# A change to a kernel

A Trainium2 kernel in raw Bass. Each change is traced through the code before it is run; then its result is given, and at the end why.

## The inputs

From the reference program:

~~~python
kernel_name = 'mk_conv_seq_d2_conv_nchw512_r4_c5bf84'
~~~

The reference program's inputs, by name, type and shape:

~~~text
x: float32 [8, 128, 32, 32]
L0_conv_ln1_g: float32 [128]
L0_conv_ln1_b: float32 [128]
L0_conv_in_w: float32 [384, 128]
L0_conv_in_b: float32 [384]
L0_conv_out_w: float32 [128, 128]
L0_conv_out_b: float32 [128]
L0_conv_ln2_g: float32 [128]
L0_conv_ln2_b: float32 [128]
L0_conv_fc1_w: float32 [256, 128]
L0_conv_fc1_b: float32 [256]
L0_conv_fc2_w: float32 [128, 256]
L0_conv_fc2_b: float32 [128]
L1_conv_wq: float32 [64, 128]
L1_conv_bq: float32 [64]
L1_conv_wk: float32 [64, 128]
L1_conv_bk: float32 [64]
L1_conv_wv: float32 [64, 128]
L1_conv_bv: float32 [64]
L1_conv_wo: float32 [128, 64]
L1_conv_bo: float32 [128]
~~~

## The kernel

This version passes the check below. Parts that the changes do not touch are left out, as marked.

~~~python
from contextlib import ExitStack
import concourse.bass as bass
from concourse import mybir
F32 = mybir.dt.float32
F32R = mybir.dt.float32r
BF16 = mybir.dt.bfloat16
ACT = mybir.ActivationFunctionType
ALU = mybir.AluOpType
AXIS_X = mybir.AxisListType.X
IMAGES, C, SIDE = 8, 128, 32
WIN = 8
KEYS = WIN * WIN
TOKENS = SIDE * SIDE
HALF = TOKENS // 2
WH = HALF // KEYS
PAIRS = WH // 2
HEADS, DH = 8, 16
QUADS = 4
HIDDEN = 256
E = 64
EPS = 1e-5
SCORE_SCALE = DH ** -0.5
VB = DH + 1
Q_, K_, O_, F1_, F2_ = 0, 1, 2, 3, 5
class Loop:
    def __init__(self, eng, i):
        self.eng, self.i, self.kept = eng, i, {}
    def number(self, a, b):
        if isinstance(self.i, int):
            return a * self.i + b
        if (a, b) not in self.kept:
            self.kept[a, b] = self.eng.snap(self.i * a + b)
        return self.kept[a, b]
    def half(self, c):
        return Half(self, c)
    def halves(self, c):
        both = self.number(2, 2 * c + 2)
        return both + 1 if isinstance(self.i, int) and self.i + c == IMAGES - 1 else both
    def image(self, c, times=1):
        return self.number(times, times * (c + 1))
    def follows(self, c):
        return not isinstance(self.i, int) or self.i + c >= 0
class Half:
    tiles, cols, early = range(4), slice(0, HALF), False
    def __init__(self, loop, c):
        self.loop, self.c, self.par = loop, c, c % 2
    def n(self, back=0, times=1):
        return self.loop.number(2 * times, times * (self.c - back + 1))
    def of_parity(self, back=0, times=1):
        return self.loop.number(times, times * ((self.c - back) // 2 + 1))
    def follows(self, back):
        return not isinstance(self.loop.i, int) or 2 * self.loop.i + self.c - back >= 0
class Part(Half):
    def __init__(self, loop, part):
        super().__init__(loop, 1)
        self.part, self.early = part, part == 0
        self.tiles, self.cols = range(2 * part, 2 * part + 2), slice(part * HALF // 2, (part + 1) * HALF // 2)
    def n(self, back=0, times=1):
        return times * (2 * IMAGES - back + (0 if back else self.part))
def build(nc, x, ln1_g, ln1_b, in_w, in_b, out_w, out_b, ln2_g, ln2_b, fc1_w, fc1_b, fc2_w, fc2_b,
          wq, bq, wk, bk, wv, bv, wo, bo, out):
    ctx = ExitStack()
    with ctx:
        def sb(name, shape, dt=F32):
            return ctx.enter_context(nc.sbuf_tensor(name, shape, dt))
        def sem(name):
            return ctx.enter_context(nc.semaphore(name))
        def sems(name, n):
            return [sem(f"{name}{k}") for k in range(n)]
# ... lines 70 to 139 left out
        def bank(name, dt=F32):
            return ctx.enter_context(nc.psum_tensor(name, [128, 512], dt))
# ... lines 142 to 179 left out
        QKV_W_LOADS, W_LOADS = 4, 16
        def col(k, n=1, rows=128):
            return cols[0:rows, k:k + n]
        def in_windows(half, v):
            return half.rearrange("p (v win row c) -> p v win row c", v=2, win=4, row=WIN)[:, v]
        def in_rows(half, v):
            return half.rearrange("p (v row win c) -> p v win row c", v=2, row=WIN, win=4)[:, v]
        def c_banks(h):
            return p_a if h.early else p_c
        def images(eng, prologue, step_even, step_odd, epilogue):
            prologue(Loop(eng, 0))
            first, last = Loop(eng, 0), Loop(eng, IMAGES - 1)
            step_even(first, more=True, c=False)
            step_odd(first, more=True, d=False)
            with eng.Fori(1, IMAGES - 1) as i:
                body = Loop(eng, i)
                step_even(body, more=True, c=True)
                step_odd(body, more=True, d=True)
            step_even(last, more=False, c=True)
            step_odd(last, more=False, d=True)
            epilogue(last)
        block = ctx.enter_context(nc.Block())
        @block.sync
        def _(sp):
            def load(dst, src, done=w_dma):
                sp.dma_start(dst, src).then_inc(done, 16)
            def column(v, n=1):
                return v.rearrange("(n p) -> p n", n=n)
            x_rows = x.rearrange("b c (h row) win -> b h c (row win)", h=2)
            def load_x(h):
                src = x_rows[h.loop.number(1, h.c // 2), h.par]
                if h.follows(2):
                    sp.wait_ge(xT_ready, h.n(2))
                if h.follows(2):
                    sp.wait_ge(x_res_set, h.n(2))
                sp.dma_start(x_in[:, h.par, :], src).then_inc(x_dma[h.par], 16)
            first = Loop(sp, 0)
            load_x(first.half(0))
            load(in_w_rows[:], in_w.rearrange("(n p) c -> p n c", n=3), qkv_w_dma)
            with nc.allow_non_contiguous_dma(reason="biases and gains, one element per partition"):
                load(col(B1), column(ln1_b), qkv_w_dma)
                load(col(G1), column(ln1_g), qkv_w_dma)
# ... lines 222 to 229 left out
            load(wq_rows[:], wq)
            with nc.allow_non_contiguous_dma(reason="biases and gains, one element per partition"):
                for k, v, n in ((OUTB, out_b, 1), (G2, ln2_g, 1), (B2, ln2_b, 1), (FC1B, fc1_b, 2), (FC2B, fc2_b, 1),
                                (BO, bo, 1)):
# ... lines 234 to 237 left out
            def spread_q(h):
                sp.wait_ge(q_high, h.n())
                if h.follows(2):
                    sp.wait_ge(scoreT_ready[PAIRS - 1], h.n(2))
                for j in range(QUADS):
                    head_pair = slice(32 * j, 32 * j + 32)
                    sp.dma_start(qd_h[head_pair, h.par, j, :].bitcast(F32), q_h[head_pair, :].bitcast(F32)).then_inc(q_high_dma, 16)
                sp.wait_ge(q_low, h.n())
                for j in range(QUADS):
                    head_pair = slice(32 * j, 32 * j + 32)
                    sp.dma_start(qd_l[head_pair, h.par, j, :].bitcast(F32), q_l[head_pair, :].bitcast(F32)).then_inc(q_low_dma, 16)
            def spread_v(h):
                sp.wait_ge(v_kept, h.n())
                if h.follows(2):
                    sp.wait_ge(attn_ready[PAIRS - 1], h.n(2))
                slot = vd[:, h.par].rearrange("row (p win) a d j -> row p win a (d j)", win=2)
                for a in range(2):
                    for win in range(2):
                        sp.dma_start(slot[64 * a:64 * a + 64, :, win, a, 0:KEYS],
                                     v_tok[64 * win:64 * win + 64, :, 64 * a:64 * a + 64]).then_inc(v_dma, 16)
            def store(loop, c):
                for half in range(2):
                    dst = out.rearrange("b c (h row) win -> b h c (row win)", h=2)[loop.number(1, c), half]
                    sp.wait_ge(fin_kept[half], loop.image(c))
                    sp.dma_start(dst, out_sb[:, half, :]).then_inc(out_dma[half], 16)
            def prologue(loop):
                sp.wait_ge(q_zero_set[0], 2)
                spread_q(loop.half(0))
                sp.wait_ge(v_const_set, 5)
                spread_v(loop.half(0))
                sp.wait_ge(q_zero_set[1], 2)
            def step_even(loop, more, c):
                if more:
                    load_x(loop.half(2))
                spread_q(loop.half(1))
                spread_v(loop.half(1))
            def step_odd(loop, more, d):
                if more:
                    load_x(loop.half(3))
                    spread_q(loop.half(2))
                    spread_v(loop.half(2))
                if d:
                    store(loop, -1)
            def epilogue(loop):
                store(loop, 0)
                for half in range(2):
                    sp.wait_ge(out_dma[half], 16 * IMAGES)
            images(sp, prologue, step_even, step_odd, epilogue)
        @block.gpsimd
        def _(pool):
            pool.memset(ident[:], 0.0).then_inc(ident_set, 1)
            pool.wait_ge(ident_set, 1)
            pool.affine_select(out=ident[:], in_=ident[:], compare_op=ALU.not_equal, fill=1.0, base=0,
                               pattern=[[-1, 128]], channel_multiplier=1).then_inc(ident_set, 1)
            pool.wait_ge(ident_set, 2)
            pool.tensor_scalar(neg_ident[:], ident[:], -1.0, None, ALU.mult).then_inc(const_ready, 1)
            pool.memset(minus_half[:], -0.5).then_inc(const_ready, 1)
            pool.memset(vd[:], 0.0).then_inc(v_const_set, 1)
            pool.wait_ge(v_const_set, 1)
            for a in range(2):
                for s in range(2):
                    pool.memset(vd[64 * a:64 * a + 64, s, :, a, DH, :], 1.0).then_inc(v_const_set, 1)
            pool.wait_ge(v_const_set, 5)
            def waited():
                pool.sem_inc(pool_waits, 1)
            def residual(h):
                pool.wait_ge(x_dma[h.par], h.of_parity(times=16))
                if h.follows(2):
                    pool.wait_ge(y1_ready, h.n(2))
                waited()
                for v in range(2):
                    last = pool.tensor_scalar(in_windows(x_res[:, h.par, :], v), in_rows(x_in[:, h.par, :], v),
                                              out_b2[:, 0:1], None, ALU.add)
                last.then_inc(x_res_set, 1)
            def rstd(h, mv, mv_set, var_set, out_, out_set, read):
                pool.wait_ge(mv_set, h.n())
                if h.follows(1):
                    pool.wait_ge(read, h.n(1))
                waited()
                tiles = slice(h.tiles[0], h.tiles[-1] + 1)
                pool.tensor_scalar(out_[:, tiles], mv[:, tiles, 1], EPS, None, ALU.add).then_inc(var_set, 1)
                pool.wait_ge(var_set, h.n())
                pool.tensor_tensor(out_[:, tiles], out_[:, tiles], minus_half[:, tiles], ALU.pow).then_inc(out_set, 1)
            def k_low_block(h):
                if h.follows(2):
                    pool.wait_ge(scoreT_ready[PAIRS - 1], h.n(2))
                pool.wait_ge(k_low, h.n())
                waited()
                pool.tensor_scalar(kd_l[:, h.par, :, 0, :], k_l[:].bitcast(F32).rearrange("p (win k) -> p win k", k=KEYS),
                                   head_a[:, 0:1], None, ALU.mult).then_inc(kd_low[0], 1)
            def hidden_low(h, t):
                pool.wait_ge(hid_high[t], h.n())
                pool.wait_ge(hid_full[t], h.n())
                if h.follows(1):
                    pool.wait_ge(fc2_ready, h.n(1))
                pool.tensor_tensor(hid_l[:, t], hid[:, t], hid_h[:, t].bitcast(F32), ALU.subtract).then_inc(hid_low[t], 1)
            def y2_low_part(h):
                pool.wait_ge(y2_high, h.n())
                pool.tensor_tensor(y2_l[:, h.par, h.cols], y2[:, h.cols], y2_h[:, h.par, h.cols].bitcast(F32), ALU.subtract).then_inc(y2_low, 1)
            def rstd1_of(h):
                rstd(h, mv1, ln1_mv, ln1_var, rstd1, ln1_rstd, xn_tok_set)
            def rstd2_of(h):
                rstd(h, mv2, ln2_mv, ln2_var, rstd2, ln2_rstd, yn_tok_set)
            def prologue(loop):
                rstd1_of(loop.half(0))
                pool.memset(qd_h[:, 1].bitcast(F32), 0.0).then_inc(q_zero_set[1], 1)
                pool.memset(qd_l[:, 1].bitcast(F32), 0.0).then_inc(q_zero_set[1], 1)
                k_low_block(loop.half(0))
                rstd1_of(loop.half(1))
                pool.wait_ge(ob_kept, 1)
                residual(loop.half(0))
            def step(loop, b, with_a, with_next, with_c, with_tail):
                a, next_a, c, tail = loop.half(b.c + 1), loop.half(b.c + 2), loop.half(b.c - 1), loop.half(b.c - 2)
                if with_tail:
                    y2_low_part(tail)
                if with_c:
                    rstd2_of(c)
                if with_a:
                    residual(a)
                    k_low_block(a)
                if with_next:
                    rstd1_of(next_a)
                if with_c:
                    hidden_low(c, 0)
                    hidden_low(c, 1)
            def step_even(loop, more, c):
                step(loop, loop.half(0), True, more, c, c)
            def step_odd(loop, more, d):
                step(loop, loop.half(1), more, more, True, d)
            def epilogue(loop):
                early, late = Part(loop, 0), Part(loop, 1)
                rstd2_of(early)
                y2_low_part(loop.half(0))
                rstd2_of(late)
                y2_low_part(early)
                y2_low_part(late)
            images(pool, prologue, step_even, step_odd, epilogue)
        @block.tensor
        def _(pe):
            def three_passes(dst, blocks, moving):
                passes = [(weight, moving_part) for (b_h, b_l), (m_h, m_l) in zip(blocks, moving)
                          for weight, moving_part in ((b_h, m_h), (b_h, m_l), (b_l, m_h))]
                for k, (weight, moving_part) in enumerate(passes):
                    last = pe.matmul(dst, weight, moving_part, start=k == 0, stop=k == len(passes) - 1)
                return last
            def weights(b):
                return wh[:, b, :], wl[:, b, :]
            def load_qkv_weights():
                pe.wait_ge(qkv_w_dma, 16 * QKV_W_LOADS)
                for k in range(3):
                    last = pe.transpose(p_score[:, C * k:C * k + C], in_w_rows[:, k, :], ident[:])
                last.then_inc(wT_ready, 1)
                pe.wait_ge(wT_kept, 1)
                for k in range(3):
                    last = pe.matmul(p_d[:, k:k + 1], wT[:, k, :], col(B1), start=True, stop=True)
                last.then_inc(bias_ready, 1)
            def load_weights():
                pe.wait_ge(w_dma, 16 * W_LOADS)
                blocks = [out_w_rows[:]] + [fc1_rows[:, k, :] for k in range(2)] + \
                         [fc2_rows[:, 0:C], fc2_rows[:, C:2 * C]] + [kv_rows[:]]
                for k, weight in enumerate(blocks):
                    pe.transpose(p_c[k // 4][:, C * (k % 4):C * (k % 4) + C], weight, ident[:])
                pe.transpose(p_c[1][0:E, 2 * C:3 * C], wo_rows[:], ident[:]).then_inc(wT_ready, 1)
            def load_biases():
                pe.wait_ge(wT_kept, 2)
                pe.wait_ge(bias_kept, 1)
                for k in range(2):
                    pe.matmul(p_d[:, 3 + k:4 + k], wT[:, 4 + k, :], col(B2), start=True, stop=True)
                pe.matmul(p_d[:, 8:9], wT[:, 3, :], qkv_b[:, 2:3], start=True, stop=True).then_inc(bias_ready, 1)
            def a_transpose(h):
                pe.wait_ge(x_dma[h.par], h.of_parity(times=16))
                if h.follows(1):
                    pe.wait_ge(v_kept, h.n(1))
                for t in range(4):
                    last = pe.transpose(p_a[0][:, C * t:C * t + C], x_in[:, h.par, C * t:C * t + C], ident[:])
                last.then_inc(xT_ready, 1)
            def a_back(h):
                pe.wait_ge(xn_tok_set, h.n())
                if h.follows(1):
                    pe.wait_ge(k_high, h.n(1))
                if h.follows(1):
                    pe.wait_ge(k_low, h.n(1))
                for t in range(4):
                    last = pe.transpose(p_a[1][:, C * t:C * t + C], xn_tok[:, t, :], ident[:])
                last.then_inc(xnT_ready, 1)
            def a_q(h):
                pe.wait_ge(xn_high, h.n())
                pe.wait_ge(xn_low, h.n())
                three_passes(p_a[0][:], [weights(Q_)], [(xn_h[:], xn_l[:])]).then_inc(q_ready, 1)
            def a_k(h):
                pe.wait_ge(xn_full, h.n())
                three_passes(p_a[1][:], [weights(K_)], [(xn_h[:], xn_l[:])]).then_inc(k_ready, 1)
            def a_v(h):
                pe.wait_ge(q_high, h.n())
                pe.wait_ge(q_low, h.n())
                for p in range(PAIRS):
                    last = pe.matmul(p_a[0][:, C * p:C * p + C], xn[:, C * p:C * p + C], wv_cols[:],
                                     start=True, stop=True)
                last.then_inc(v_ready, 1)
            def b_score(h, p):
# ... lines 438 to 445 left out
                for j in range(QUADS):
                    for win, rows in ((1, 2 * KEYS), (0, KEYS)):
                        last = pe.matmul(p_score[0:rows, 2 * KEYS * j:2 * KEYS * (j + 1)],
                                         qd_h[:, h.par, j, 2 * KEYS * p:2 * KEYS * p + rows],
                                         kd_h[:, h.par, 2 * p + win], start=True, stop=True)
                last.then_inc(score_ready[p], 1)
            def b_scoreT(h, p):
                pe.wait_ge(max_wide_ready[p], h.n())
                if p == 0:
                    pe.wait_ge(q_low_dma, h.n(times=16 * QUADS))
                    pe.wait_ge(kd_low[0], h.n())
                    pe.wait_ge(kd_low[1], h.n())
                    if h.follows(1):
                        pe.wait_ge(probs_ready[PAIRS - 1], h.n(1))
                else:
                    pe.wait_ge(probs_ready[p - 1], h.n())
                dst = p_scoreT[:].rearrange("row (win j q) -> row win j q", win=2, j=QUADS)
                for j in range(QUADS):
                    pe.matmul(dst[:, :, j, :], max_wide[:, p % 2, 2 * j:2 * j + 2, :],
                              neg_ident[:], start=j == 0, stop=False, skip_group_check=True)
                for win in range(2):
                    window = 2 * p + win
                    for k, (kd, qd) in enumerate(((kd_h, qd_h), (kd_h, qd_l), (kd_l, qd_h))):
                        last = pe.matmul(dst[:, win], kd[:, h.par, window], qd[:, h.par, :, KEYS * window:KEYS * (window + 1)],
                                         start=False, stop=win == 1 and k == 2, skip_group_check=True)
                last.then_inc(scoreT_ready[p], 1)
            def b_attn(h, p):
                pe.wait_ge(probs_ready[p], h.n())
                if p == 0:
                    pe.wait_ge(v_dma, h.n(times=16 * 4))
                    if h.follows(1):
                        pe.wait_ge(o_tok_ready[PAIRS - 1], h.n(1))
                else:
                    pe.wait_ge(o_tok_ready[p - 1], h.n())
                for win in range(2):
                    for j in range(QUADS):
                        last = pe.matmul(p_attn[64 * win:64 * win + 64, 2 * VB * j:2 * VB * (j + 1)],
                                         probs[:, p % 2, win, j, :],
                                         vd[:, h.par, 2 * p + win, :, :, j].rearrange("row a d -> row (a d)"),
                                         start=True, stop=True)
                last.then_inc(attn_ready[p], 1)
            def c_transpose(h):
                pe.wait_ge(o_tok_ready[h.tiles[-1]], h.loop.half(h.c).n())
                if h.early:
                    pe.wait_ge(v_kept, 2 * IMAGES)
                    pe.wait_ge(k_low, 2 * IMAGES)
                elif h.follows(1):
                    pe.wait_ge(hid_high[0], h.n(1))
                    pe.wait_ge(hid_full[0], h.n(1))
                for t in h.tiles:
                    last = pe.transpose(c_banks(h)[0][:, C * t:C * t + C], o_tok[:, t, :], ident[:])
                last.then_inc(oT_ready, 1)
            def c_project(h):
                pe.wait_ge(o_high, h.n())
                pe.wait_ge(o_low, h.n())
                pe.wait_ge(w_ready, 2)
                three_passes(c_banks(h)[0][:, h.cols], [weights(O_)], [(o_h[:, h.cols], o_l[:, h.cols])]).then_inc(proj_ready, 1)
            def c_yT(h):
                pe.wait_ge(y1_ready, h.n())
                for t in h.tiles:
                    last = pe.transpose(c_banks(h)[0][:, C * t:C * t + C], y1[:, h.par, C * t:C * t + C], ident[:])
                last.then_inc(yT_ready, 1)
            def c_back(h):
                pe.wait_ge(yn_tok_set, h.n())
                for t in h.tiles:
                    last = pe.transpose(c_banks(h)[0][:, C * t:C * t + C], yn_tok[:, t, :], ident[:])
                last.then_inc(ynT_ready, 1)
            def c_fc1(h, t):
                pe.wait_ge(yn_high, h.n())
                pe.wait_ge(yn_low, h.n())
                if t == 1:
                    if h.follows(1):
                        pe.wait_ge(kv_kept, h.n(1))
                three_passes(c_banks(h)[t][:, h.cols], [weights(F1_ + t)], [(yn_h[:, h.cols], yn_l[:, h.cols])]
                             ).then_inc(fc1_ready[t], 1)
            def c_fc2(h):
                pe.wait_ge(hid_high[0], h.n())
                pe.wait_ge(hid_low[0], h.n())
                pe.wait_ge(hid_high[1], h.n())
                pe.wait_ge(hid_low[1], h.n())
                three_passes(c_banks(h)[1][:, h.cols], [weights(F2_), weights(F2_ + 1)],
                             [(hid_h[:, t, h.cols], hid_l[:, t, h.cols]) for t in range(2)]).then_inc(fc2_ready, 1)
            def c_kv(h):
                pe.wait_ge(y2_ready, h.n())
                for t in h.tiles:
                    last = pe.matmul(c_banks(h)[1][:, C * t:C * t + C], y2[:, C * t:C * t + C], wT[:, 8, :],
                                     start=True, stop=True)
                last.then_inc(kv_ready, 1)
            def d_kvT(loop, c):
                pe.wait_ge(kv_kept, loop.halves(c))
                if loop.follows(c - 1):
                    pe.wait_ge(fin_kept[1], loop.image(c - 1))
                for n in range(8):
                    tile = kv_tok[:, n // 4, n % 4]
                    last = pe.matmul(p_d[0:E, 0:E], tile[:, E:2 * E], tile[:, 0:E], start=n == 0, stop=n == 7)
                last.then_inc(kvT_ready, 1)
            def d_bT(loop, c):
                pe.wait_ge(kvT_kept, loop.image(c))
                pe.sem_inc(pe_waits, 1)
                pe.matmul(p_d[0:E, 0:C], kvT[:], wT[0:E, 9, :], start=True, stop=True).then_inc(bT_ready, 1)
            def d_mT(loop, c):
                pe.wait_ge(bT_kept, loop.image(c))
                pe.matmul(p_d[:, 0:C], wq_rows[:], bT[:], start=True, stop=True)
                pe.matmul(p_d[:, C:C + 1], bT[:], col(BQ, rows=E), start=True, stop=True).then_inc(mT_ready, 1)
            def d_final(loop, c, half, dst):
                if half == 0:
                    pe.wait_ge(m_high, loop.image(c))
                    pe.wait_ge(m_low, loop.image(c))
                    pe.wait_ge(d_kept, loop.image(c))
                    pe.wait_ge(y2_low, loop.halves(c))
                elif dst is p_d:
                    pe.wait_ge(fin_kept[0], loop.image(c))
                three_passes(dst[:], [(m_h[:], m_l[:])], [(y2_h[:, half], y2_l[:, half])]).then_inc(fin_ready[half], 1)
            def prologue(loop):
                a = loop.half(0)
                pe.wait_ge(ident_set, 2)
                a_transpose(a)
                load_qkv_weights()
                a_back(a)
                pe.wait_ge(w_ready, 1)
                a_q(a)
                a_k(a)
                a_v(a)
                load_weights()
                a_transpose(loop.half(1))
                load_biases()
                pe.wait_ge(const_ready, 4)
            def step(loop, b, with_a, with_next, with_c, with_tail, with_d, with_last=False):
                a, next_a, c, tail = loop.half(b.c + 1), loop.half(b.c + 2), loop.half(b.c - 1), loop.half(b.c - 2)
                b_score(b, 0)
                if with_c:
                    c_transpose(c)
                if with_a:
                    a_back(a)
                b_score(b, 1)
                b_scoreT(b, 0)
                if with_c:
                    c_project(c)
                b_score(b, 2)
                if with_tail:
                    c_fc2(tail)
                b_attn(b, 0)
                if with_c:
                    c_yT(c)
                if with_a:
                    a_q(a)
                if with_tail:
                    c_kv(tail)
                b_scoreT(b, 1)
                b_score(b, 3)
                if with_d:
                    d_kvT(loop, -1)
                if with_a:
                    a_k(a)
                b_attn(b, 1)
                if with_a:
                    a_v(a)
                if with_d:
                    d_bT(loop, -1)
                b_scoreT(b, 2)
                if with_c:
                    c_back(c)
                if with_d:
                    d_mT(loop, -1)
                if with_next:
                    a_transpose(next_a)
                if with_last:
                    c_transpose(Part(loop, 0))
                b_attn(b, 2)
                if with_d:
                    d_final(loop, -1, 0, p_d)
                b_scoreT(b, 3)
                if with_last:
                    c_project(Part(loop, 0))
                if with_c:
                    c_fc1(c, 0)
                    c_fc1(c, 1)
                if with_d:
                    d_final(loop, -1, 1, p_d)
                b_attn(b, 3)
            def step_even(loop, more, c):
                step(loop, loop.half(0), True, more, c, c, False)
            def step_odd(loop, more, d):
                step(loop, loop.half(1), more, more, True, d, d, not more)
            def epilogue(loop):
                early, late = Part(loop, 0), Part(loop, 1)
                c_yT(early)
                c_transpose(late)
                c_fc2(loop.half(0))
                c_project(late)
                c_kv(loop.half(0))
                c_back(early)
                c_yT(late)
                c_fc1(early, 0)
                c_fc1(early, 1)
                c_back(late)
                c_fc2(early)
                c_fc1(late, 0)
                c_fc1(late, 1)
                c_kv(early)
                c_fc2(late)
                c_kv(late)
                d_kvT(loop, 0)
                d_bT(loop, 0)
                d_mT(loop, 0)
                d_final(loop, 0, 0, p_d)
                pe.wait_ge(v_kept, 2 * IMAGES)
                d_final(loop, 0, 1, p_a[0])
            images(pe, prologue, step_even, step_odd, epilogue)
        @block.scalar
        def _(act):
            def load_exp_table(h):
                if h.follows(1):
                    act.wait_ge(exp_table, h.n(1))
                act.activation(table_sink[:, 0:1], ident[:, 0:1], ACT.Exp).then_inc(exp_table, 1)
            def load_silu_table(h):
                if h.follows(1):
                    act.wait_ge(silu_table, h.n(1))
                act.activation(table_sink[:, 1:2], ident[:, 0:1], ACT.Silu).then_inc(silu_table, 1)
            def a_xn(h):
                act.wait_ge(xnT_ready, h.n())
                if h.follows(1):
                    act.wait_ge(q_ready, h.n(1))
                if h.follows(1):
                    act.wait_ge(v_ready, h.n(1))
                for dst, done in ((xn_h, xn_high), (xn, xn_full)):
                    for v in range(2):
                        last = act.activation(in_windows(dst[:], v), in_rows(p_a[1][:], v), ACT.Copy)
                    last.then_inc(done, 1)
            def a_q(h):
                act.wait_ge(q_ready, h.n())
                if h.follows(1):
                    act.wait_ge(q_high_dma, h.n(1, times=16 * QUADS))
                act.activation(q_h[:], p_a[0][:], ACT.Identity, bias=qkv_b[:, 0:1]).then_inc(q_high, 1)
            def a_k(h):
                act.wait_ge(k_ready, h.n())
                if h.follows(1):
                    act.wait_ge(kd_high[0], h.n(1))
                if h.follows(1):
                    act.wait_ge(kd_high[1], h.n(1))
                act.activation(k_h[:], p_a[1][:], ACT.Identity, bias=qkv_b[:, 1:2]).then_inc(k_high, 1)
            def a_k_block(h, a):
                if h.follows(2):
                    act.wait_ge(scoreT_ready[PAIRS - 1], h.n(2))
                act.wait_ge(k_high, h.n())
                act.activation(kd_h[:, h.par, :, a, :], k_h[:].bitcast(F32).rearrange("p (win k) -> p win k", k=KEYS),
                               ACT.Copy, scale=head_a[:, a:a + 1]).then_inc(kd_high[a], 1)
            def a_k_low_block(h):
                if h.follows(2):
                    act.wait_ge(scoreT_ready[PAIRS - 1], h.n(2))
                act.wait_ge(k_low, h.n())
                act.activation(kd_l[:, h.par, :, 1, :], k_l[:].bitcast(F32).rearrange("p (win k) -> p win k", k=KEYS),
                               ACT.Copy, scale=head_a[:, 1:2]).then_inc(kd_low[1], 1)
            def a_v(h):
                act.wait_ge(v_ready, h.n())
                if h.follows(1):
                    act.wait_ge(v_dma, h.n(1, times=16 * 4))
                act.activation(v_tok[:], p_a[0][:], ACT.Copy).then_inc(v_kept, 1)
            def b_exp(h, p):
                act.wait_ge(scoreT_ready[p], h.n())
                if p < 2:
                    if h.follows(1):
                        act.wait_ge(attn_ready[p + 2], h.n(1))
                else:
                    act.wait_ge(attn_ready[p - 2], h.n())
                act.activation(probs[:, p % 2], p_scoreT[:].rearrange("row (win j q) -> row win j q", win=2, j=QUADS),
                               ACT.Exp, scale=SCORE_SCALE).then_inc(probs_ready[p], 1)
            def b_widen(h, p):
                act.wait_ge(max_ready[p], h.n())
                act.wait_ge(scoreT_ready[p - 2], h.n())
                act.activation(max_wide[:, p % 2], row_max[:, p % 2].unsqueeze(2).to_broadcast([128, HEADS, KEYS]),
                               ACT.Copy).then_inc(max_wide_ready[p], 1)
            def c_y2(h):
                act.wait_ge(y2_ready, h.n())
                if h.follows(2):
                    act.wait_ge(fin_ready[h.par], h.of_parity(2))
                act.activation(y2_h[:, h.par, h.cols], y2[:, h.cols], ACT.Copy).then_inc(y2_high, 1)
            def c_o(h):
                act.wait_ge(oT_ready, h.n())
                if h.follows(1):
                    act.wait_ge(proj_ready, h.n(1))
                act.activation(o_h[:, h.cols], c_banks(h)[0][:, h.cols], ACT.Copy).then_inc(o_high, 1)
            def c_yn(h):
                act.wait_ge(ynT_ready, h.n())
                if h.follows(1):
                    act.wait_ge(fc1_ready[1], h.n(1))
                act.activation(yn_h[:, h.cols], c_banks(h)[0][:, h.cols], ACT.Copy).then_inc(yn_high, 1)
            def c_silu(h, t):
                act.wait_ge(fc1_ready[t], h.n())
                if h.follows(1):
                    act.wait_ge(fc2_ready, h.n(1))
                if h.follows(1):
                    act.wait_ge(hid_low[t], h.n(1))
                act.activation(hid_h[:, t, h.cols], c_banks(h)[t][:, h.cols], ACT.Silu, bias=fc1_b2[:, t:t + 1]
                               ).then_inc(hid_high[t], 1)
                act.activation(hid[:, t, h.cols], c_banks(h)[t][:, h.cols], ACT.Silu, bias=fc1_b2[:, t:t + 1]
                               ).then_inc(hid_full[t], 1)
            def d_out(loop, c, half):
                act.wait_ge(fin_ready[half], loop.image(c))
                if loop.follows(c - 1):
                    act.wait_ge(out_dma[half], loop.image(c - 1, times=16))
                for v in range(2):
                    last = act.activation(in_rows(out_sb[:, half, :], v), in_windows(p_d[:], v), ACT.Identity,
                                          bias=d_col[:, 0:1])
                last.then_inc(fin_kept[half], 1)
            def prologue(loop):
                a = loop.half(0)
                act.wait_ge(ident_set, 2)
                act.activation(table_sink[:, 2:3], ident[:, 0:1], ACT.Exp)
                act.wait_ge(const_ready, 4)
                act.wait_ge(bias_kept, 1)
                a_xn(a)
                a_q(a)
                a_k(a)
                a_k_block(a, 0)
                a_k_block(a, 1)
                a_k_low_block(a)
                a_v(a)
            def step(loop, b, with_a, with_next, with_c, with_tail, with_d, with_last=False):
                a, next_a, c, tail = loop.half(b.c + 1), loop.half(b.c + 2), loop.half(b.c - 1), loop.half(b.c - 2)
                load_exp_table(b)
                if with_a:
                    a_xn(a)
                b_exp(b, 0)
                b_widen(b, 2)
                if with_tail:
                    c_y2(tail)
                if with_a:
                    a_q(a)
                b_exp(b, 1)
                if with_a:
                    a_k(a)
                    a_k_block(a, 0)
                    a_v(a)
                b_widen(b, 3)
                b_exp(b, 2)
                if with_c:
                    c_yn(c)
                if with_last:
                    c_o(Part(loop, 0))
                if with_a:
                    a_k_block(a, 1)
                if with_d:
                    d_out(loop, -1, 0)
                if with_a:
                    a_k_low_block(a)
                b_exp(b, 3)
                load_silu_table(b)
                if with_c:
                    c_silu(c, 0)
                    c_silu(c, 1)
                if not with_last:
                    c_o(b)
                if with_d:
                    d_out(loop, -1, 1)
            def step_even(loop, more, c):
                step(loop, loop.half(0), True, more, c, c, False)
            def step_odd(loop, more, d):
                step(loop, loop.half(1), more, more, True, d, d, not more)
            def epilogue(loop):
                early, late = Part(loop, 0), Part(loop, 1)
                c_o(late)
                c_y2(loop.half(0))
                c_yn(early)
                c_silu(early, 0)
                c_silu(early, 1)
                c_yn(late)
                c_y2(early)
                c_silu(late, 0)
                c_silu(late, 1)
                c_y2(late)
                d_out(loop, 0, 0)
            images(act, prologue, step_even, step_odd, epilogue)
        @block.vector
        def _(dve):
            dve.memset(qd_h[:, 0].bitcast(F32), 0.0).then_inc(q_zero_set[0], 1)
            dve.memset(qd_l[:, 0].bitcast(F32), 0.0).then_inc(q_zero_set[0], 1)
            dve.wait_ge(ident_set, 2)
            heads = ident[:].rearrange("p (j a d) -> p a j d", j=QUADS, a=2)
            for a in range(2):
                dve.tensor_reduce(head_a[:, a:a + 1], heads[:, a], mybir.AxisListType.XY, ALU.add).then_inc(const_ready, 1)
            def load_qkv_weights():
                dve.wait_ge(wT_ready, 1)
                dve.tensor_copy(wT[:, 0:3, :], p_score[:, 0:3 * C]).then_inc(wT_kept, 1)
                dve.wait_ge(wT_kept, 1)
                dve.tensor_scalar(w_full[:, Q_:K_ + 1, :], wT[:, 0:2, :], col(G1), None, ALU.mult)
                dve.tensor_scalar(wv_cols[:].rearrange("p (a d j) -> p a d j", a=2, d=DH),
                                  wT[:, 2, :].rearrange("p (j a d) -> p a d j", j=QUADS, a=2), col(G1), None, ALU.mult
                                  ).then_inc(w_scaled, 1)
                dve.wait_ge(w_scaled, 1)
                dve.tensor_copy(wh[:, 0:2], w_full[:, 0:2]).then_inc(w_high, 1)
                dve.wait_ge(w_high, 1)
                dve.tensor_tensor(wl[:, 0:2], w_full[:, 0:2], wh[:, 0:2].bitcast(F32), ALU.subtract).then_inc(w_ready, 1)
                dve.wait_ge(bias_ready, 1)
                dve.tensor_tensor(qkv_b[:], p_d[:, 0:3], col(INB, 3), ALU.add).then_inc(bias_kept, 1)
            def load_weights():
                dve.wait_ge(wT_ready, 2)
                dve.tensor_copy(wT[:, 3:7, :], p_c[0][:])
                dve.tensor_copy(wT[0:E, 9, :], p_c[1][0:E, 2 * C:3 * C])
                dve.tensor_copy(wT[:, 7:9, :], p_c[1][:, 0:2 * C]).then_inc(wT_kept, 1)
            def load_biases():
                dve.wait_ge(bias_ready, 2)
                dve.tensor_tensor(fc1_b2[:], p_d[:, 3:5], col(FC1B, 2), ALU.add)
                dve.tensor_tensor(out_b2[:], p_d[:, 8:9], col(OUTB), ALU.add).then_inc(ob_kept, 1)
            def split_weights():
                dve.wait_ge(wT_kept, 2)
                dve.tensor_copy(w_full[:, O_, :], wT[:, 3, :])
                dve.tensor_scalar(w_full[:, F1_:F1_ + 2, :], wT[:, 4:6, :], col(G2), None, ALU.mult)
                dve.tensor_copy(w_full[:, F2_:F2_ + 2, :], wT[:, 6:8, :]).then_inc(w_scaled, 1)
                dve.wait_ge(w_scaled, 2)
                dve.tensor_copy(wh[:, 2:7], w_full[:, 2:7]).then_inc(w_high, 1)
                dve.wait_ge(w_high, 2)
                dve.tensor_tensor(wl[:, 2:7], w_full[:, 2:7], wh[:, 2:7].bitcast(F32), ALU.subtract).then_inc(w_ready, 1)
            def statistics(h, src, ready, stats, stats_set, mv, mv_set, read):
                dve.wait_ge(ready, h.n())
                for t in h.tiles:
                    last = dve.bn_stats(stats[:, t, :], src[:, C * t:C * t + C])
                last.then_inc(stats_set, 1)
                if h.follows(1):
                    dve.wait_ge(read, h.n(1))
                dve.wait_ge(stats_set, h.n())
                dve.sem_inc(dve_waits, 1)
                for t in h.tiles:
                    last = dve.bn_aggr(mv[:, t, :], stats[:, t, :])
                last.then_inc(mv_set, 1)
            def normalise(h, dst, src, mv, rstd, rstd_set, done, read):
                dve.wait_ge(rstd_set, h.n())
                if h.follows(1):
                    dve.wait_ge(read, h.n(1))
                for t in h.tiles:
                    last = dve.tensor_scalar(dst[:, t, :], src[:, C * t:C * t + C], mv[:, t, 0:1], rstd[:, t:t + 1],
                                             ALU.subtract, ALU.mult)
                last.then_inc(done, 1)
            def a_stats(h):
                statistics(h, p_a[0], xT_ready, stats1, ln1_stats, mv1, ln1_mv, xn_tok_set)
            def a_norm(h):
                normalise(h, xn_tok, p_a[0], mv1, rstd1, ln1_rstd, xn_tok_set, xnT_ready)
            def a_xn(h):
                dve.wait_ge(xn_full, h.n())
                if h.follows(1):
                    dve.wait_ge(k_ready, h.n(1))
                for v in range(2):
                    last = dve.tensor_tensor(in_windows(xn_l[:], v), in_rows(p_a[1][:], v),
                                             in_windows(xn_h[:].bitcast(F32), v), ALU.subtract)
                last.then_inc(xn_low, 1)
            def a_q(h):
                dve.wait_ge(q_high, h.n())
                if h.follows(1):
                    dve.wait_ge(q_low_dma, h.n(1, times=16 * QUADS))
                dve.scalar_tensor_tensor(q_l[:], p_a[0][:], qkv_b[:, 0:1], q_h[:].bitcast(F32),
                                         ALU.add, ALU.subtract).then_inc(q_low, 1)
            def a_k(h):
                dve.wait_ge(k_high, h.n())
                if h.follows(1):
                    dve.wait_ge(kd_low[0], h.n(1))
                if h.follows(1):
                    dve.wait_ge(kd_low[1], h.n(1))
                dve.scalar_tensor_tensor(k_l[:], p_a[1][:], qkv_b[:, 1:2], k_h[:].bitcast(F32),
                                         ALU.add, ALU.subtract).then_inc(k_low, 1)
            def b_max(h, p):
                dve.wait_ge(score_ready[p], h.n())
                if p < 2:
                    if h.follows(1):
                        dve.wait_ge(max_wide_ready[p + 2], h.n(1))
                else:
                    dve.wait_ge(max_wide_ready[p - 2], h.n())
                dve.tensor_reduce(row_max[:, p % 2], p_score[:].rearrange("row (h k) -> row h k", h=HEADS), AXIS_X, ALU.max
                                  ).then_inc(max_ready[p], 1)
            def b_widen_first(h, p):
                dve.wait_ge(max_ready[p], h.n())
                if h.follows(1):
                    dve.wait_ge(scoreT_ready[p + 2], h.n(1))
                dve.tensor_copy(max_wide[:, p], row_max[:, p].unsqueeze(2).to_broadcast([128, HEADS, KEYS])
                                ).then_inc(max_wide_ready[p], 1)
            def b_norm(h, p):
                dve.wait_ge(attn_ready[p], h.n())
                if p == 0:
                    if h.follows(1):
                        dve.wait_ge(oT_ready, h.n(1))
                heads = p_attn[:, 0:HEADS * VB].rearrange("row (h d) -> row h d", h=HEADS)
                dve.reciprocal(inv_sum[:], heads[:, :, DH]).then_inc(inv_ready[p], 1)
                dve.wait_ge(inv_ready[p], h.n())
                dve.tensor_tensor(o_tok[:, p, :].rearrange("row (h d) -> row h d", h=HEADS), heads[:, :, 0:DH],
                                  inv_sum[:].unsqueeze(2).to_broadcast([128, HEADS, DH]), ALU.mult
                                  ).then_inc(o_tok_ready[p], 1)
            def c_o(h):
                dve.wait_ge(o_high, h.n())
                if h.follows(1):
                    dve.wait_ge(proj_ready, h.n(1))
                dve.tensor_tensor(o_l[:, h.cols], c_banks(h)[0][:, h.cols], o_h[:, h.cols].bitcast(F32), ALU.subtract).then_inc(o_low, 1)
            def c_y1(h):
                dve.wait_ge(proj_ready, h.n())
                dve.wait_ge(x_res_set, h.loop.half(h.c).n())
                if h.follows(2):
                    dve.wait_ge(y2_ready, h.n(2))
                dve.tensor_tensor(y1[:, h.par, h.cols], c_banks(h)[0][:, h.cols], x_res[:, h.par, h.cols], ALU.add
                                  ).then_inc(y1_ready, 1)
            def c_stats(h):
                statistics(h, c_banks(h)[0], yT_ready, stats2, ln2_stats, mv2, ln2_mv, yn_tok_set)
            def c_norm(h):
                normalise(h, yn_tok, c_banks(h)[0], mv2, rstd2, ln2_rstd, yn_tok_set, ynT_ready)
            def c_yn(h):
                dve.wait_ge(yn_high, h.n())
                dve.tensor_tensor(yn_l[:, h.cols], c_banks(h)[0][:, h.cols], yn_h[:, h.cols].bitcast(F32), ALU.subtract).then_inc(yn_low, 1)
            def c_y2(h):
                dve.wait_ge(fc2_ready, h.n())
                if h.follows(1):
                    dve.wait_ge(y2_low, h.n(1))
                dve.wait_ge(y1_ready, h.n())
                dve.scalar_tensor_tensor(y2[:, h.cols], c_banks(h)[1][:, h.cols], col(FC2B), y1[:, h.par, h.cols],
                                         ALU.add, ALU.add).then_inc(y2_ready, 1)
            def c_kv(h):
                dve.wait_ge(kv_ready, h.n())
                if h.follows(2):
                    dve.wait_ge(kvT_ready, h.of_parity(2))
                tiles = slice(h.tiles[0], h.tiles[-1] + 1)
                dve.tensor_tensor(kv_tok[:, h.par, tiles], c_banks(h)[1][:].rearrange("row (t e) -> row t e", t=4)[:, tiles],
                                  kv_bias[:].unsqueeze(1).to_broadcast([128, len(h.tiles), 2 * E]), ALU.add
                                  ).then_inc(kv_kept, 1)
            def d_kvT(loop, c):
                dve.wait_ge(kvT_ready, loop.image(c))
                dve.tensor_scalar(kvT[:], p_d[0:E, 0:E], 1.0 / TOKENS, None, ALU.mult).then_inc(kvT_kept, 1)
            def d_bT(loop, c):
                dve.wait_ge(bT_ready, loop.image(c))
                dve.tensor_copy(bT[:], p_d[0:E, 0:C]).then_inc(bT_kept, 1)
# ... lines 971 to 982 left out
            def hidden_low(h, t):
                dve.wait_ge(hid_high[t], h.n())
                dve.wait_ge(hid_full[t], h.n())
                dve.wait_ge(fc2_ready, h.n(1))
                dve.tensor_tensor(hid_l[:, t, h.cols], hid[:, t, h.cols], hid_h[:, t, h.cols].bitcast(F32), ALU.subtract).then_inc(hid_low[t], 1)
            def d_out_last(loop):
                dve.wait_ge(fin_ready[1], loop.image(0))
                dve.wait_ge(out_dma[1], loop.image(-1, times=16))
                for v in range(2):
                    last = dve.tensor_scalar(in_rows(out_sb[:, 1, :], v), in_windows(p_a[0][:], v), d_col[:, 0:1],
                                             None, ALU.add)
                last.then_inc(fin_kept[1], 1)
            def prologue(loop):
# ... lines 996 to 1001 left out
                a_k(a)
                a_stats(loop.half(1))
                load_weights()
                load_biases()
                a_norm(loop.half(1))
            def step(loop, b, with_a, with_next, with_c, with_tail, with_d, with_last=False):
                a, next_a, c, tail = loop.half(b.c + 1), loop.half(b.c + 2), loop.half(b.c - 1), loop.half(b.c - 2)
                b_max(b, 0)
                b_widen_first(b, 0)
                if with_c:
                    c_o(c)
                b_max(b, 1)
                b_widen_first(b, 1)
                if with_c:
                    c_y1(c)
                b_max(b, 2)
                if with_a:
                    a_xn(a)
                if with_tail:
                    c_y2(tail)
                b_norm(b, 0)
                if not with_c:
                    split_weights()
                if with_c:
                    c_stats(c)
                if with_a:
                    a_q(a)
                if with_tail:
                    c_kv(tail)
                b_max(b, 3)
                if with_d:
                    d_kvT(loop, -1)
                if with_c:
                    c_norm(c)
                if with_a:
                    a_k(a)
                if with_d:
                    d_bT(loop, -1)
                b_norm(b, 1)
                if with_d:
                    d_mT(loop, -1)
                if with_next:
                    a_stats(next_a)
                if with_c:
                    c_yn(c)
                if with_last:
                    c_o(Part(loop, 0))
                b_norm(b, 2)
                if with_last:
                    c_y1(Part(loop, 0))
                if with_next:
                    a_norm(next_a)
                b_norm(b, 3)
            def step_even(loop, more, c):
                step(loop, loop.half(0), True, more, c, c, False)
            def step_odd(loop, more, d):
                step(loop, loop.half(1), more, more, True, d, d, not more)
            def epilogue(loop):
                early, late = Part(loop, 0), Part(loop, 1)
                c_stats(early)
                c_o(late)
                c_y2(loop.half(0))
                c_norm(early)
                c_y1(late)
                c_kv(loop.half(0))
                c_yn(early)
                c_stats(late)
                hidden_low(early, 0)
                hidden_low(early, 1)
                c_norm(late)
                c_yn(late)
                c_y2(early)
                c_kv(early)
                hidden_low(late, 0)
                hidden_low(late, 1)
                c_y2(late)
                c_kv(late)
                d_kvT(loop, 0)
                d_bT(loop, 0)
                d_mT(loop, 0)
                d_out_last(loop)
            images(dve, prologue, step_even, step_odd, epilogue)
_INS = ['x', 'L0_conv_ln1_g', 'L0_conv_ln1_b', 'L0_conv_in_w', 'L0_conv_in_b', 'L0_conv_out_w', 'L0_conv_out_b',
        'L0_conv_ln2_g', 'L0_conv_ln2_b', 'L0_conv_fc1_w', 'L0_conv_fc1_b', 'L0_conv_fc2_w', 'L0_conv_fc2_b',
        'L1_conv_wq', 'L1_conv_bq', 'L1_conv_wk', 'L1_conv_bk', 'L1_conv_wv', 'L1_conv_bv', 'L1_conv_wo', 'L1_conv_bo']
def kernel(**inputs):
    import numpy as np
    import concourse.bacc as bacc
    from concourse.bass_utils import run_bass_kernel_spmd
    nc = bacc.Bacc("TRN2", target_bir_lowering=False, num_devices=1)
    arrays, args = {}, []
    for name in _INS:
        a = np.ascontiguousarray(inputs[name])
        arrays[f"in_{name}"] = a
        args.append(nc.dram_tensor(f"in_{name}", a.shape, mybir.dt.from_np(a.dtype), kind="ExternalInput").ap())
    args.append(nc.dram_tensor("out", (IMAGES, C, SIDE, SIDE), F32, kind="ExternalOutput").ap())
    build(nc, *args)
    result = run_bass_kernel_spmd(nc, [arrays], core_ids=[0])
    return result.results[0]["out"]
~~~

## The check

Each version is built for the chip and then run in the instruction-level simulator with its race detector on. The run must end, and the outputs must be finite and agree with the reference within bounds. A version can fail by a data race, a semaphore race, a deadlock, NaN or inf, wrong values, a read of memory that it has not written, or a refusal by the build. The simulator fills memory that was never written with NaN and refuses most reads of bytes that still belong to an earlier tile.

## Change 1, to the kernel above

~~~diff
--- before.py
+++ after.py
@@ -346,7 +346,7 @@
                 rstd1_of(loop.half(1))
                 pool.wait_ge(ob_kept, 1)
                 residual(loop.half(0))
-            def step(loop, b, with_a, with_next, with_c, with_tail):
+            def step(loop, b, with_a, with_next, with_c, with_tail, with_last=False):
                 a, next_a, c, tail = loop.half(b.c + 1), loop.half(b.c + 2), loop.half(b.c - 1), loop.half(b.c - 2)
                 if with_tail:
                     y2_low_part(tail)
@@ -359,16 +359,18 @@
                     rstd1_of(next_a)
                 if with_c:
                     hidden_low(c, 0)
+                if with_last:
+                    rstd2_of(Part(loop, 0))
+                if with_c:
                     hidden_low(c, 1)
             def step_even(loop, more, c):
                 step(loop, loop.half(0), True, more, c, c)
             def step_odd(loop, more, d):
-                step(loop, loop.half(1), more, more, True, d)
+                step(loop, loop.half(1), more, more, True, d, not more)
             def epilogue(loop):
                 early, late = Part(loop, 0), Part(loop, 1)
-                rstd2_of(early)
+                rstd2_of(late)
                 y2_low_part(loop.half(0))
-                rstd2_of(late)
                 y2_low_part(early)
                 y2_low_part(late)
             images(pool, prologue, step_even, step_odd, epilogue)
@@ -513,7 +515,7 @@
             def c_fc1(h, t):
                 pe.wait_ge(yn_high, h.n())
                 pe.wait_ge(yn_low, h.n())
-                if t == 1:
+                if t == 1 and not h.early:
                     if h.follows(1):
                         pe.wait_ge(kv_kept, h.n(1))
                 three_passes(c_banks(h)[t][:, h.cols], [weights(F1_ + t)], [(yn_h[:, h.cols], yn_l[:, h.cols])]
@@ -631,13 +633,13 @@
                 early, late = Part(loop, 0), Part(loop, 1)
                 c_yT(early)
                 c_transpose(late)
-                c_fc2(loop.half(0))
                 c_project(late)
-                c_kv(loop.half(0))
                 c_back(early)
                 c_yT(late)
+                c_fc2(loop.half(0))
                 c_fc1(early, 0)
                 c_fc1(early, 1)
+                c_kv(loop.half(0))
                 c_back(late)
                 c_fc2(early)
                 c_fc1(late, 0)
@@ -805,14 +807,14 @@
             def epilogue(loop):
                 early, late = Part(loop, 0), Part(loop, 1)
                 c_o(late)
+                c_yn(early)
                 c_y2(loop.half(0))
-                c_yn(early)
                 c_silu(early, 0)
                 c_silu(early, 1)
                 c_yn(late)
-                c_y2(early)
                 c_silu(late, 0)
                 c_silu(late, 1)
+                c_y2(early)
                 c_y2(late)
                 d_out(loop, 0, 0)
             images(act, prologue, step_even, step_odd, epilogue)
@@ -1060,20 +1062,20 @@
                 early, late = Part(loop, 0), Part(loop, 1)
                 c_stats(early)
                 c_o(late)
-                c_y2(loop.half(0))
                 c_norm(early)
                 c_y1(late)
-                c_kv(loop.half(0))
                 c_yn(early)
                 c_stats(late)
+                c_y2(loop.half(0))
+                c_norm(late)
                 hidden_low(early, 0)
                 hidden_low(early, 1)
-                c_norm(late)
                 c_yn(late)
+                c_kv(loop.half(0))
                 c_y2(early)
-                c_kv(early)
                 hidden_low(late, 0)
                 hidden_low(late, 1)
+                c_kv(early)
                 c_y2(late)
                 c_kv(late)
                 d_kvT(loop, 0)
~~~

### Trace

1. The hunks, in diff order.
 - Pool `step`: a `with_last` flag puts `rstd2_of(Part(loop, 0))` between the two `hidden_low` calls (mv2, rstd2, ln2_var, ln2_rstd, hid_low[1]).
 - Pool `step_odd` passes `not more`; the Pool epilogue keeps only `rstd2_of(late)`, ahead of the y2_low parts.
 - PE `c_fc1`: an early part no longer waits for kv_kept.
 - PE epilogue: `c_fc2(half 0)` and `c_kv(half 0)` move later (p_c[1]).
 - ACT epilogue: `c_yn(early)` goes before `c_y2(half 0)`, and `c_y2(early)` after both late silus.
 - DVE epilogue: `c_y2`/`c_kv` of half 0, `c_norm(late)` and `c_kv(early)` move.

2. Which trips get the new Pool call? The first odd step and the Fori body have more=True, so the flag is False there. Only the last odd step has it, with loop.i = 7. The half counts are c=15 for hidden half 14; `Part.n()` gives 16 early, 17 late, and `n(1)` gives 15 for both. ln2_var and ln2_rstd go 15, 16, 17 on Pool alone.

3. Can Pool block on ln2_mv >= 16 before it issues hid_low[1] = 15? The producer is DVE `c_stats(early)`, first in its epilogue, needing yT_ready 16 from PE `c_yT(early)`, first in its own. The PE step before it needs y2_low 14 (`halves(-1)`), which Pool gave at the step's start, and kv_kept 14. ACT `c_silu(14, t)` needs hid_low[t] >= 14 only. hid_low[1] = 15 is first wanted by PE `c_fc2(half 0)`, behind c_yT(early). No cycle. Parts of b_score, d_mT and the DVE prologue are not printed; the diff does not touch them.

4. Does early rstd2 overwrite live data? It writes tiles 0:2 after `wait_ge(read, h.n(1))`, yn_tok_set >= 15, when c_norm(14) has read them. Late writes tiles 2:4, disjoint from what c_norm(early) reads.

5. The removed wait: `c_banks(early)` is p_a, so `c_fc1(early, 1)` writes p_a[1] columns 0:256, while the kv result of half 14 lies in p_c[1]. The earlier p_a[1] readers end at k_low 16, awaited by `c_transpose(early)`. Late still waits kv_kept >= 15 before p_c[1].

6. The four queues by hand.
 - PE c_yT(e); c_transpose(l) on hid_full[0] 15; c_project(l) on o_high/o_low 17, from ACT c_o(l) and DVE c_o(l).
 - DVE c_norm(e) on ln2_rstd 16; c_y1(l) on proj_ready 17. PE c_back(e) then c_yT(l) follow.
 - ACT c_yn(e) on ynT_ready 16, DVE c_yn(e), c_stats(l) on yT_ready 17.
 - PE c_fc2(14) on hid_low 15 gives fc2_ready 15; DVE c_y2(14) gives y2_ready 15; ACT c_y2(14).
 - Pool rstd2(l) on ln2_mv 17; DVE c_norm(l).
 - PE c_fc1(e,0), c_fc1(e,1) free ACT's early silus, and these free DVE hidden_low(e). c_fc1(e,1) no longer needs c_kv(14), which DVE now runs later.
 - PE c_kv(14), c_back(l); ACT c_yn(l); DVE c_yn(l), c_kv(14) gives kv_kept 15.
 - PE c_fc2(e), c_fc1(l,0), c_fc1(l,1) on kv_kept 15; ACT late silus; DVE c_y2(e) needs y2_low 15, from Pool after ACT's y2_high 15: met.
 - DVE hidden_low(l); PE c_kv(e), c_fc2(l); DVE c_kv(e), c_y2(l). ACT c_y2(e) and c_y2(l) feed y2_low 16 and 17, which only d_final awaits. The chain ends.

7. Is y2 overwritten under PE `c_kv(14)`? DVE c_y2(e) follows DVE c_kv(14), which waited kv_ready 15. ACT's and Pool's reads of it are covered by y2_low >= 15. The late write touches only columns 256:512, so the delayed ACT `c_y2(early)` still finds 0:256 intact.

8. PSUM banks. The Trainium skill's PSUM page makes two engines in one bank and quadrant a collision even at different columns. p_c[1]: c_fc2(14) waits hid_low[1], which Pool raises after hid_full[1]; c_kv(14) waits y2_ready; c_fc1(l,1) waits kv_kept; c_fc2(l) waits hid_low[1] 17. p_a[1]: c_fc2(e) waits hid_low[1] 16, and c_kv(e) waits y2_ready 16. p_c[0] passes from transpose to project to yT to back by o_low, y1_ready 17 and yn_tok_set 17.

9. hid_low[1] is raised by Pool (15) and DVE (16): can they swap, now Pool is later? DVE's `wait_ge(fc2_ready, h.n(1))` demands 15, and c_fc2(14) had waited for Pool's 15. Ordered.

10. Weighing: no fault survives. The riskiest new access is `c_fc1(early, 1)` without its wait; the bank choice p_a[1] and `pe.wait_ge(k_low, 2 * IMAGES)` close it. The forecast is a pass.

Verdict before the run: it passes the check (chance of passing: 91 in 100).

### Result

The version passed the check.

## Why change 1 passed

A near version deadlocked:

~~~text
DeadlockException: Deadlock detected!
simulate(): machine quiescent with 33 timeline(s) still parked — deadlock:
  core 0 I-1792: parked on SemWait { wait: SyncWait { sync_type: semaphore, id: 202, ant_name: Some("kv_kept"), wait_mode: sem_ge_imm, wait_value: Some(15), wait_reg: None }, receive_overhead_ns: 29 }
  core 0 I-2295: parked on SemWait { wait: SyncWait { sync_type: semaphore, id: 190, ant_name: Some("fc1_ready1"), wait_mode: sem_ge_imm, wait_value: Some(16), wait_reg: None }, receive_overhead_ns: 4 }
[cut]
~~~

From that version to this one:

~~~diff
--- before.py
+++ after.py
@@ -516,5 +516,5 @@
                 pe.wait_ge(yn_high, h.n())
                 pe.wait_ge(yn_low, h.n())
-                if t == 1:
+                if t == 1 and not h.early:
                     if h.follows(1):
                         pe.wait_ge(kv_kept, h.n(1))
~~~

The riskiest place is the moved kv work of half 14. On PE, `c_kv(loop.half(0))` now stands behind `c_fc1(early, 1)`. On DVE, `c_kv(loop.half(0))` stands behind both `hidden_low(early, ...)` calls.

`if t == 1 and not h.early:` keeps this order acyclic. Without it, `c_fc1(early, 1)` waits for `kv_kept` 15, since `Part.n(1)` is 2·8 − 1. Only DVE's `c_kv(loop.half(0))` raises that value, and it needs `kv_ready` 15 from the PE call queued behind the blocked wait. DVE also sits earlier, in `hidden_low(early, 1)`, on ACT's `c_silu(early, 1)`, which needs `fc1_ready[1]` 16.

The message fits: I-1792 is parked on `kv_kept` 15 and I-2295 on `fc1_ready1` 16. They are likely the PE wait and the ACT wait; the text names no engine.

Dropping the wait is sound because `c_banks(early)` is `p_a`, while the kv result of half 14 lies in `p_c[1]`. The last readers of `p_a[1]` are covered by `pe.wait_ge(k_low, 2 * IMAGES)` in `c_transpose(early)`. The late part still waits for `kv_kept` 15 before it writes `p_c[1]`. The deciding rule comes from the code: a queue blocked on a wait cannot issue the later instruction that would feed it.

The trace in hindsight. The forecast was right. Steps 5 and 6 decided it: step 5 places the early product in `p_a[1]` and the kv result in `p_c[1]`, and step 6 follows the four queues and notes that `c_fc1(e,1)` "no longer needs c_kv(14)". It did not spell out the cycle that the old wait would close. Step 3 set aside the left-out lines of b_score, d_mT and the DVE prologue. The simulator pass settles that the run ends and that no race was reported there; it leaves the bank timing of step 8 on a chip not run.

To carry over. When work is moved behind an instruction on its queue, check whether that instruction waits, directly or through other engines, for the moved work. Before such a wait is dropped, check that the write's bank is not the one it guarded.
